# A change to a kernel

A Trainium2 kernel in Tile for eight cores. Each change is traced through the code before it is run; then its result is given, and at the end why.

## The inputs

From the reference program:

~~~python
kernel_name = 'mk_xattn_ffn_d1_seqx_r4_84614f'
~~~

The reference program's inputs, by name, type and shape, before any split over the cores:

~~~text
x: bfloat16 [8, 512, 512]
ctx_512: bfloat16 [8, 64, 128]
L0_xattn_Wq: bfloat16 [512, 512]
L0_xattn_Wkv_expand: bfloat16 [1024, 128]
L0_xattn_Wout: bfloat16 [512, 512]
L0_ffn_router_w: bfloat16 [8, 512]
L0_ffn_wg: bfloat16 [8, 512, 256]
L0_ffn_wu: bfloat16 [8, 512, 256]
L0_ffn_wd: bfloat16 [8, 256, 512]
L0_ffn_sg_w: bfloat16 [512, 256]
L0_ffn_sg_b: bfloat16 [256]
L0_ffn_su_w: bfloat16 [512, 256]
L0_ffn_su_b: bfloat16 [256]
L0_ffn_sd_w: bfloat16 [256, 512]
L0_ffn_sd_b: bfloat16 [512]
~~~

## The kernel

This version passes the check below.

~~~python
import concourse.bass as bass
import concourse.tile as tile
from concourse import mybir
from concourse.libnrt import PhysicalAddress, get_dma_mask_from_physical, logical_to_physical_core_id
from concourse.masks import make_identity
BF = mybir.dt.bfloat16
F32 = mybir.dt.float32
U32 = mybir.dt.uint32
ALU = mybir.AluOpType
ACT = mybir.ActivationFunctionType
AX = mybir.AxisListType
EXPERTS = 8
NEG = -1.0e30
def input_shard_spec():
    cores = ("core_a", "core_b", "hbm")
    return {"x": (cores, None, None), "ctx_512": (cores, None, None)}
def kernel(tc, ins, outs):
    nc = tc.nc
    ins = {k: v[:] for k, v in ins.items()}
    out = outs[0][:]
    ctxs = []
    def pool(cm):
        p = cm.__enter__()
        ctxs.append(cm)
        return p
    const = pool(tc.sbuf_pool(name="const", bufs=1))
    work = pool(tc.sbuf_pool(name="work", bufs=2))
    small = pool(tc.sbuf_pool(name="small", bufs=4))
    ps = pool(tc.psum_pool(name="ps", bufs=8))
    def bank(shape, dt=F32):
        return ps.tile(shape, dt, name="bank", tag="bank")
    xt = const.tile([128, 4, 512], BF, name="xt")
    ctxT = const.tile([128, 2, 64], BF, name="ctxT")
    wkvT = const.tile([128, 1, 1024], BF, name="wkvT")
    wqT = const.tile([128, 4, 512], BF, name="wqT", tag="wqT")
    woT = const.tile([128, 4, 512], BF, name="woT")
    for c in (0, 1):
        nc.sync.dma_start(out=xt[:, c, :], in_=ins["x"][0, c * 128:(c + 1) * 128, :])
    nc.sync.dma_start_transpose(out=wqT[:], in_=ins["L0_xattn_Wq"])
    nc.sync.dma_start_transpose(out=wkvT[:], in_=ins["L0_xattn_Wkv_expand"])
    nc.sync.dma_start_transpose(out=ctxT[:, 0:1, :], in_=ins["ctx_512"][0])
    for c in (2, 3):
        nc.sync.dma_start(out=xt[:, c, :], in_=ins["x"][0, c * 128:(c + 1) * 128, :])
    nc.sync.dma_start_transpose(out=woT[:], in_=ins["L0_xattn_Wout"])
    rw_n = const.tile([8, 512], BF, name="rw_n")
    nc.sync.dma_start(out=rw_n[:], in_=ins["L0_ffn_router_w"])
    NE = EXPERTS + 1
    wgA = const.tile([128, NE, 4, 256], BF, name="wgA")
    wuA = const.tile([128, NE, 4, 256], BF, name="wuA")
    wdA = const.tile([128, NE, 2, 512], BF, name="wdA")
    wg, wu, wd = ([w[:, e] for e in range(NE)] for w in (wgA, wuA, wdA))
    sgb = const.tile([128, 2], BF, name="sgb")
    sub = const.tile([128, 2], BF, name="sub")
    sdb = const.tile([128, 512], BF, name="sdb")
    for e in [8] + list(range(8)):
        g_s = ins["L0_ffn_sg_w"] if e == 8 else ins["L0_ffn_wg"][e]
        u_s = ins["L0_ffn_su_w"] if e == 8 else ins["L0_ffn_wu"][e]
        d_s = ins["L0_ffn_sd_w"] if e == 8 else ins["L0_ffn_wd"][e]
        nc.sync.dma_start(out=wg[e][:], in_=g_s.rearrange("(c p) i -> p c i", p=128))
        nc.sync.dma_start(out=wu[e][:], in_=u_s.rearrange("(c p) i -> p c i", p=128))
        nc.sync.dma_start(out=wd[e][:], in_=d_s.rearrange("(c p) h -> p c h", p=128))
        if e == 8:
            with nc.allow_non_contiguous_dma("bias columns"):
                nc.sync.dma_start(out=sgb[:], in_=ins["L0_ffn_sg_b"].rearrange("(c p) -> p c", p=128))
                nc.sync.dma_start(out=sub[:], in_=ins["L0_ffn_su_b"].rearrange("(c p) -> p c", p=128))
            nc.sync.dma_start(out=sdb[:], in_=ins["L0_ffn_sd_b"].rearrange("(a h) -> a h", a=1).to_broadcast([128, 512]))
    E = mybir.EngineType
    ctxs.append(tc.manual_schedule(engines={E.PE, E.Activation, E.DVE, E.Pool}))
    ctxs[-1].__enter__()
    ident = const.tile([128, 128], BF, name="ident")
    make_identity(nc, ident[:])
    half = const.tile([128, 1], F32, name="half")
    nc.gpsimd.memset(half[:], -0.5)
    junk = const.tile([128, 512], BF, name="junk")
    warm = const.tile([128, 512], BF, name="warm")
    nc.vector.memset(warm[:], 0.0)
    kbd = const.tile([128, 4, 4, 64], BF, name="kbd")
    nc.vector.memset(kbd[:], 0.0)
    vbd = const.tile([128, 8, 66], BF, name="vbd")
    nc.vector.memset(vbd[:], 0.0)
    mrow = const.tile([128, 512], BF, name="mrow")
    nc.vector.memset(mrow[:], 0.0)
    mask_t = const.tile([128, 8, 64], BF, name="mask_t")
    nc.gpsimd.memset(mask_t[:], 0.0)
    nc.gpsimd.affine_select(out=mask_t[:], in_=mask_t[:], compare_op=ALU.is_ge, fill=NEG, base=0,
                            pattern=[[0, 8], [-1, 64]], channel_multiplier=1)
    sel = const.tile([128, 8, 2, 64], BF, name="sel")
    nc.gpsimd.memset(sel[:], 0.0)
    nc.gpsimd.memset(vbd[0:64, :, 64:65], 1.0)
    nc.gpsimd.memset(vbd[64:128, :, 65:66], 1.0)
    def mm(o, l, r, start=True, stop=True):
        nc.tensor.matmul(o, lhsT=l, rhs=r, start=start, stop=stop)
    wb = bank([128, 512])
    for i in range(9):
        mm(wb[:], warm[:, 0:128], warm[:])
    def ln_bn(src):
        st = small.tile([128, 6], F32, name="st")
        nc.vector.bn_stats(out=st[:], in_=src)
        return st
    def ln_stats(src, st=None, neg=None):
        st = st or ln_bn(src)
        mv = small.tile([128, 2], F32, name="mv")
        nc.vector.bn_aggr(out=mv[:], in_=st[:])
        rs = small.tile([128, 1], F32, name="rs")
        nc.vector.tensor_scalar_add(rs[:], mv[:, 1:2], 1e-5)
        if neg is not None:
            nc.gpsimd.tensor_scalar_mul(neg[:], mv[:, 0:1], -1.0)
        nc.gpsimd.tensor_tensor(out=rs[:], in0=rs[:], in1=half[:], op=ALU.pow)
        return mv, rs
    def ln_norm(src, dst, s):
        nc.vector.tensor_scalar(out=dst, in0=src, scalar1=s[0][:, 0:1], scalar2=s[1][:], op0=ALU.subtract, op1=ALU.mult)
    def ln_sum_act(src):
        sm = small.tile([128, 1], F32, name="sm")
        nc.scalar.activation(junk[:], src, ACT.Identity, accum_out=sm[:])
        nm = small.tile([128, 1], F32, name="nm")
        nc.gpsimd.tensor_scalar_mul(nm[:], sm[:], -1.0 / 512)
        return nm
    def ln_sq_act(src, nm):
        sq = small.tile([128, 1], F32, name="sq")
        nc.scalar.activation(junk[:], src, ACT.Square, bias=nm[:], accum_out=sq[:])
        nc.gpsimd.tensor_scalar(out=sq[:], in0=sq[:], scalar1=1.0 / 512, scalar2=1e-5, op0=ALU.mult, op1=ALU.add)
        nc.gpsimd.tensor_tensor(out=sq[:], in0=sq[:], in1=half[:], op=ALU.pow)
        return sq
    def ln_norm_act(src, dst, nm, rs):
        nb = small.tile([128, 1], F32, name="nb")
        nc.gpsimd.tensor_tensor(out=nb[:], in0=nm[:], in1=rs[:], op=ALU.mult)
        nc.scalar.activation(dst, src, ACT.Identity, bias=nb[:], scale=rs[:])
    def tpose(src, n=4):
        tp = bank([128, 4, 128], BF)
        for h in range(n):
            nc.tensor.transpose(tp[:, h, :], src(h), ident[:])
        return tp
    vec, act = nc.vector.tensor_copy, nc.scalar.copy
    SL, SP, NT = 56, 64, 96
    xhT = const.tile([128, 4, 512], BF, name="xhT")
    xh = [const.tile([128, 512], BF, name=f"xh{c}", tag=f"xh{c}") for c in range(4)]
    qT = const.tile([128, 4, 512], BF, name="qT", tag="qT")
    pT = const.tile([128, 8, 512], BF, name="pT", tag="pT")
    anT = const.tile([128, 4, 512], BF, name="anT")
    x1 = const.tile([128, 4, 512], F32, name="x1")
    x2 = const.tile([128, 4, 512], BF, name="x2")
    x2T = const.tile([128, 4, 512], BF, name="x2T")
    s1, s2, nmax, ans, opb, stb, shb, avb, scb, qpb, gub = ({} for _ in range(11))
    def xh_t(c, eng):
        tp = tpose(lambda h: xh[c][:, h * 128:(h + 1) * 128])
        eng(xhT[:, :, c * 128:(c + 1) * 128], tp[:])
    def xh_n(c):
        ln_norm(xt[:, c, :], xh[c][:], s1[c])
    def tk(hf):
        return slice(hf * 256, hf * 256 + 256)
    def q_part(hf, i, o):
        if o == 0:
            qpb[hf, i] = bank([128, 2, 256])
        oc = 2 * i + o
        for h in range(4):
            mm(qpb[hf, i][:, o, :], wqT[:, h, oc * 128:(oc + 1) * 128], xhT[:, h, tk(hf)], h == 0, h == 3)
    def q_out(hf, i, eng):
        eng(qT[:, 2 * i:2 * i + 2, tk(hf)], qpb.pop((hf, i))[:])
    def q_mm(hf, i, eng):
        q_part(hf, i, 0)
        q_part(hf, i, 1)
        q_out(hf, i, eng)
    def q_chunk(c, ocs, eng=None):
        if ocs[0] == 0:
            qpb[c] = bank([128, 4, 128])
        for oc in ocs:
            for h in range(4):
                mm(qpb[c][:, oc, :], wqT[:, h, oc * 128:(oc + 1) * 128], xhT[:, h, c * 128:(c + 1) * 128], h == 0, h == 3)
        if eng:
            eng(qT[:, :, c * 128:(c + 1) * 128], qpb.pop(c)[:])
    def scores(c, hf):
        if hf == 0:
            nmax[c] = small.tile([128, 16], BF, name="nmax")
        sp = bank([128, 8, 64])
        flat = sp[:].rearrange("p a b -> p (a b)")
        for o in range(2):
            oc = 2 * hf + o
            mm(flat[:, o * 256:(o + 1) * 256], qT[:, oc, c * 128:(c + 1) * 128],
               kbd[:, oc].rearrange("p a b -> p (a b)"), o == 0, (o == 1 and c > 0))
        if c == 0:
            mm(flat, ident[:], mask_t[:].rearrange("p a b -> p (a b)"), False, True)
        scb[c, hf] = sp
    def s_max(c, hf):
        sp = scb.pop((c, hf))
        nc.vector.tensor_reduce(out=nmax[c][:, 8 * hf:8 * hf + 8], in_=sp[:], axis=AX.X, op=ALU.max, negate=True)
    def nmax_t(hf, eng):
        tp = bank([16, 2, 128], BF)
        for j in range(2):
            nc.tensor.transpose(tp[:, j, :], nmax[2 * hf + j][:], ident[:])
        eng(mrow[0:16, tk(hf)], tp[:].rearrange("p a b -> p (a b)"))
    def st_main(hf, k):
        sp = stb[hf, k] = bank([128, 2, 256])
        for j in range(2):
            mm(sp[:, j, :], kbd[:, k, 2 * j:2 * j + 2, :].rearrange("p a b -> p (a b)"), qT[:, k, tk(hf)], j == 0, False)
    def st_fin(hf, k):
        sp = stb.pop((hf, k))
        for j in range(2):
            mm(sp[:, j, :], sel[:, 2 * k + j].rearrange("p a b -> p (a b)"), mrow[:, tk(hf)], False, j == 1)
        nc.scalar.activation(pT[:, 2 * k:2 * k + 2, tk(hf)], sp[:], ACT.Exp)
    def av_mm(c, hf):
        ap_ = avb[c, hf] = bank([128, 4, 66])
        for g in range(4):
            mm(ap_[:, g, :], pT[:, 4 * hf + g, c * 128:(c + 1) * 128], vbd[:, 4 * hf + g, :])
    def av_dv(c0, hf):
        rcs = [small.tile([128, 4, 2], F32, name="rc") for _ in range(2)]
        for j in range(2):
            nc.vector.reciprocal(rcs[j][:], avb[c0 + j, hf][:, :, 64:66])
        for j in range(2):
            an = small.tile([128, 4, 2, 32], BF, name="an")
            nc.vector.tensor_tensor(out=an[:], in0=avb.pop((c0 + j, hf))[:, :, 0:64].rearrange("p g (j d) -> p g j d", j=2),
                                    in1=rcs[j][:].unsqueeze(3).to_broadcast([128, 4, 2, 32]), op=ALU.mult)
            ans[c0 + j, hf] = an[:].rearrange("p g j d -> p (g j d)")
    def av(c0, hf):
        av_mm(c0, hf)
        av_mm(c0 + 1, hf)
        av_dv(c0, hf)
    def an_t(c, hf, eng):
        tp = bank([128, 2, 128], BF)
        for o in range(2):
            nc.tensor.transpose(tp[:, o, :], ans[c, hf][:, o * 128:(o + 1) * 128], ident[:])
        eng(anT[:, 2 * hf:2 * hf + 2, c * 128:(c + 1) * 128], tp[:])
    def o_mm(c):
        op_ = opb[c] = bank([128, 512])
        if c < 2:
            mm(op_[:], ident[:], xt[:, c, :], True, False)
        for o in range(4):
            mm(op_[:], anT[:, o, c * 128:(c + 1) * 128], woT[:, o, :], c >= 2 and o == 0, o == 3)
        if c >= 2:
            nc.vector.tensor_tensor(out=x1[:, c, :], in0=op_[:], in1=xt[:, c, :], op=ALU.add)
    def o_stats(c):
        s2[c] = ln_stats(opb[c][:] if c < 2 else x1[:, c, :])
    def o_norm(c):
        ln_norm(x1[:, c, :], x2[:, c, :], s2[c])
    def x1_copy(c):
        act(x1[:, c, :], opb[c][:])
    def x1_bias(c):
        nc.gpsimd.tensor_tensor(out=x1[:, c, :], in0=x1[:, c, :], in1=sdb[:], op=ALU.add)
    def x2_t(c, eng):
        tp = tpose(lambda h: x2[:, c, h * 128:(h + 1) * 128])
        eng(x2T[:, :, c * 128:(c + 1) * 128], tp[:])
    lpb, msk, comb, lgs = {}, {}, {}, {}
    def rout(hf):
        lpb[hf] = bank([128, 2, 8])
        for j in range(2):
            c = 2 * hf + j
            for h in range(4):
                mm(lpb[hf][:, j, :], x2T[:, h, c * 128:(c + 1) * 128], rwT[:, h, :], h == 0, h == 3)
    def top2(hf):
        lg = lpb[hf]
        top = small.tile([128, 2, 8], F32, name="top")
        idx = small.tile([128, 2, 8], U32, name="idx")
        for j in range(2):
            nc.vector.max(out=top[:, j, :], in_=lg[:, j, :])
        for j in range(2):
            nc.vector.max_index(out=idx[:, j, :], in_max=top[:, j, :], in_values=lg[:, j, :])
        m0 = small.tile([128, 2, 8], F32, name="m0")
        m1 = small.tile([128, 2, 8], F32, name="m1")
        msk[hf] = small.tile([128, 2, 8], BF, name="msk")
        comb[hf] = small.tile([128, 2, 8], BF, name="comb")
        i8 = iota8[:].unsqueeze(1).to_broadcast([128, 2, 8])
        nc.vector.tensor_tensor(out=m0[:], in0=i8, in1=idx[:, :, 0:1].to_broadcast([128, 2, 8]), op=ALU.is_equal)
        nc.vector.tensor_tensor(out=m1[:], in0=i8, in1=idx[:, :, 1:2].to_broadcast([128, 2, 8]), op=ALU.is_equal)
        nc.vector.tensor_tensor(out=msk[hf][:], in0=m0[:], in1=m1[:], op=ALU.add)
    posms = const.tile([128, 4, 8], BF, name="posms")
    P = [const.tile([128, SP, 8], BF, name=f"P{c}", tag=f"xh{c}") for c in range(4)]
    Wa = const.tile([128, 4, 2, 8, 32], BF, name="Wa")
    def prefix(hf):
        pp = bank([128, 24])
        mm(pp[:, 0:16], tri[:], msk[hf][:].rearrange("p c e -> p (c e)"), True, False)
        mm(pp[:, 16:24], triK[:], msk[hf][:, 1, :], False, False)
        mm(pp[:, 16:24], onesK[:], msk[hf][:, 0, :], False, True)
        nc.vector.scalar_tensor_tensor(out=posms[:, 2 * hf:2 * hf + 2, :], in0=msk[hf][:], scalar=-200.0,
                                       in1=pp[:, 0:16].rearrange("p (c e) -> p c e", c=2), op0=ALU.mult, op1=ALU.add)
        posm1 = posms[:, 2 * hf + 1, :]
        nc.vector.scalar_tensor_tensor(out=posm1, in0=pp[:, 16:24], scalar=-1024.0 * NT, in1=posm1, op0=ALU.add, op1=ALU.max)
    def onehot(c):
        nc.vector.tensor_tensor(out=P[c][:], in0=(iota_s, iota_r)[c % 2][:], in1=posms[:, c, :].unsqueeze(1).to_broadcast([128, SP, 8]),
                                op=ALU.is_equal)
    def combs(hf):
        nc.vector.tensor_tensor(out=comb[hf][:], in0=msk[hf][:], in1=lpb[hf][:], op=ALU.mult)
    def overs(hf):
        nc.vector.scalar_tensor_tensor(out=over[:, 2 * hf:2 * hf + 2, :], in0=posms[:, 2 * hf:2 * hf + 2, :],
                                       scalar=float(SL - 200), in1=msk[hf][:], op0=ALU.is_ge, op1=ALU.mult)
    def weigh(hf):
        for j in range(2):
            c = 2 * hf + j
            nc.gpsimd.tensor_tensor(out=Wa[:, c].rearrange("t w e s -> t w s e"), in0=P[c][:].rearrange("t (w s) e -> t w s e", w=2),
                                    in1=comb[hf][:, j, :].unsqueeze(1).unsqueeze(1).to_broadcast([128, 2, 32, 8]), op=ALU.mult)
    over = const.tile([128, 4, 8], BF, name="over")
    cover = const.tile([128, 8, 4], F32, name="cover")
    ones_c = const.tile([128, 1], BF, name="ones_c")
    flag = const.tile([1, 1], mybir.dt.int32, name="flag")
    def overflow_sum():
        fb = bank([1, 32])
        mm(fb[:], ones_c[:], over[:].rearrange("p c e -> p (c e)"))
        nc.vector.tensor_reduce(out=flag[:], in_=fb[:], axis=AX.X, op=ALU.max)
    def overflow_experts():
        _, (n,) = nc.values_load_multi_w_load_instructions(
            flag[0:1, 0:1], engines=(E.PE, E.Activation, E.DVE, E.Pool, E.SP), min_val=0, max_val=128, bass_reorder=False)
        with tc.If(n > 0):
            for hf in range(2):
                nc.vector.tensor_tensor(out=cover[:, :, 2 * hf:2 * hf + 2].rearrange("p e c -> p c e"),
                                        in0=over[:, 2 * hf:2 * hf + 2, :], in1=comb[hf][:], op=ALU.mult)
            hd = const.tile([128, 3, 512], BF, name="hd", tag="pT")
            gp = bank([128, 512])
            up = bank([128, 512])
            with tc.For_i(0, EXPERTS, 1) as e:
                for ic in range(2):
                    for b, w in ((gp, wgA), (up, wuA)):
                        for h in range(4):
                            mm(b[:], w[:, bass.ds(e, 1), h, ic * 128:(ic + 1) * 128].rearrange("p a i -> p (a i)"), x2T[:, h, :],
                               h == 0, h == 3)
                    nc.scalar.activation(hd[:, 2, :], gp[:], ACT.Silu)
                    nc.vector.tensor_tensor(out=hd[:, ic, :], in0=up[:], in1=hd[:, 2, :], op=ALU.mult)
                for c in range(4):
                    yb = (gp, up)[c % 2]
                    for ic in range(2):
                        mm(yb[:], hd[:, ic, c * 128:(c + 1) * 128],
                           wdA[:, bass.ds(e, 1), ic, :].rearrange("p a i -> p (a i)"), ic == 0, ic == 1)
                    nc.vector.scalar_tensor_tensor(out=x1[:, c, :], in0=yb[:],
                                                   scalar=cover[:, bass.ds(e, 1), c:c + 1].rearrange("p a c -> p (a c)"),
                                                   in1=x1[:, c, :], op0=ALU.mult, op1=ALU.add)
    sbf = const.tile([128, 4], F32, name="sbf")
    hs = const.tile([128, 2, 512], BF, name="hs")
    def sh_mm(hf, ic, parts=(0, 1)):
        if 0 in parts:
            shb[hf, ic] = bank([128, 2, 256])
        gp = shb[hf, ic]
        for b in parts:
            for h in range(4):
                mm(gp[:, b, :], (wg, wu)[b][8][:, h, ic * 128:(ic + 1) * 128], x2T[:, h, tk(hf)], h == 0, h == 3)
    def sh_act(hf, ic):
        gp = shb.pop((hf, ic))
        sg = work.tile([128, 256], BF, name="sgs")
        nc.scalar.activation(sg[:], gp[:, 0, :], ACT.Silu, bias=sbf[:, ic:ic + 1])
        nc.vector.scalar_tensor_tensor(out=hs[:, ic, tk(hf)], in0=gp[:, 1, :], scalar=sbf[:, 2 + ic:3 + ic], in1=sg[:],
                                       op0=ALU.add, op1=ALU.mult)
    XgT = [const.tile([128, 4, 8, NT], BF, name=f"XgT{h}") for h in range(2)]
    hT = [const.tile([128, 2, 8, NT], BF, name=f"hT{h}") for h in range(2)]
    WT = const.tile([128, 4, 4, 128], BF, name="WT", tag="qT")
    Y = const.tile([128, 2, 3, 2, 512], BF, name="Y")
    def dispatch(hf, eh, engs):
        es = slice(4 * eh, 4 * eh + 4)
        for h in range(4):
            bk = bank([128, 4, NT])
            for c, lo, hi in ((0, 0, SL), (1, NT - SL, SL), (1, SL, NT)):
                r0 = c * (NT - SP)
                if hi > lo:
                    mm(bk[:, :, lo:hi].rearrange("p e s -> p s e"), x2[:, 2 * hf + c, h * 128:(h + 1) * 128],
                       P[2 * hf + c][:, lo - r0:hi - r0, es], c == 0, hi == NT)
            engs[h](XgT[hf][:, h, es, :], bk[:])
    def gu_mm(hf, p, k):
        b, w = gub[hf, p, k] = bank([128, 2, 2, NT]), (wg, wu)[k]
        for j in range(2):
            for ic in range(2):
                for h in range(4):
                    mm(b[:, j, ic, :], w[2 * p + j][:, h, ic * 128:(ic + 1) * 128],
                       XgT[hf][:, h, 2 * p + j], h == 0, h == 3)
    def gu_act(hf, p):
        sg = work.tile([128, 2, 2, NT], BF, name="sg")
        nc.scalar.activation(sg[:], gub[hf, p, 0][0][:], ACT.Silu)
        nc.vector.tensor_tensor(out=hT[hf][:, :, 2 * p:2 * p + 2, :].rearrange("q i j n -> q j i n"),
                                in0=gub[hf, p, 1][0][:], in1=sg[:], op=ALU.mult)
    def gate_up(hf, p):
        gu_mm(hf, p, 0)
        gu_mm(hf, p, 1)
        gu_act(hf, p)
    def down(hf, k, q, eng, lo=0, hi=512):
        down_y(hf, k, q, eng, lo, hi, down_mm(hf, k, q, lo, hi))
    def down_y(hf, k, q, eng, lo, hi, yb):
        eng(Y[:, hf, k, q, lo:hi], yb[:])
    def down_mm(hf, k, q, lo=0, hi=512):
        yb = bank([128, hi - lo])
        for ic in range(2):
            for j in range(4):
                mm(yb[32 * j:32 * j + 32, :], hT[hf][:, ic, 4 * q + j, 32 * k:32 * k + 32], wd[4 * q + j][:, ic, lo:hi], ic == 0, ic == 1)
        return yb
    def w_t(c, eng):
        tp = bank([128, 4, 128], BF)
        for i in range(4):
            nc.tensor.transpose(tp[:, i, :], Wa[:, c, i // 2, 4 * (i % 2):4 * (i % 2) + 4, :].rearrange("t e s -> t (e s)"), ident[:])
        eng(WT[:, c], tp[:])
    pieces = [(0, 0, 512), (1, 0, 512), (2, 0, 256), (3, 0, 256), (2, 256, 512), (3, 256, 512)]
    res = [const.tile([128, hi - lo], BF, name=f"res{i}") for i, (c, lo, hi) in enumerate(pieces)]
    obs = {}
    def comb_grp(i, g, stop=False):
        c, lo, hi = pieces[i]
        mm(obs[i][:], WT[:, c, g, :], Y[:, c // 2, c % 2 + g // 2, g % 2, lo:hi], False, stop)
    def comb_a(i):
        c, lo, hi = pieces[i]
        obs[i] = bank([128, hi - lo])
        for ic in range(2):
            mm(obs[i][:], hs[:, ic, c * 128:(c + 1) * 128], wd[8][:, ic, lo:hi], ic == 0, False)
        for g in range(3):
            comb_grp(i, g)
    def comb_b(i):
        c, lo, hi = pieces[i]
        comb_grp(i, 3, True)
        nc.vector.tensor_tensor(out=res[i][:], in0=obs[i][:], in1=x1[:, c, lo:hi], op=ALU.add)
    s1[0] = ln_stats(xt[:, 0, :])
    st1 = ln_bn(xt[:, 1, :])
    xh_n(0)
    s1[1] = ln_stats(xt[:, 1, :], st1)
    nc.gpsimd.memset(sel[0:16], 1.0)
    nc.gpsimd.affine_select(out=sel[0:16], in_=sel[0:16], compare_op=ALU.is_equal, fill=0.0, base=0,
                            pattern=[[-2, 8], [-1, 2], [0, 64]], channel_multiplier=1)
    nc.gpsimd.affine_select(out=sel[64:128], in_=sel[64:128], compare_op=ALU.is_ge, fill=NEG, base=0,
                            pattern=[[0, 8], [0, 2], [-1, 64]], channel_multiplier=1)
    nc.gpsimd.tensor_copy(mrow[64:128, 0:64], ident[64:128, 64:128])
    xh_t(0, vec)
    xh_n(1)
    nc.gpsimd.tensor_copy(ctxT[:, 1, :], ctxT[:, 0, :])
    q_chunk(0, (0,))
    xh_t(1, vec)
    q_chunk(0, (1,))
    kp = bank([128, 4, 64])
    for c in range(4):
        mm(kp[:, c, :], wkvT[:, 0, c * 128:(c + 1) * 128], ctxT[:, 0, :])
    for j in range(4):
        nc.scalar.mul(kbd[32 * j:32 * j + 32, :, j, :], kp[32 * j:32 * j + 32, :, :], float(32 ** -0.5))
    q_chunk(0, (2, 3), vec)
    q_chunk(1, (0, 1, 2, 3), act)
    nm2 = small.tile([128, 1], F32, name="nm")
    s1[2] = ln_stats(xt[:, 2, :], neg=nm2)
    nb2 = small.tile([128, 1], F32, name="nb")
    nc.gpsimd.tensor_tensor(out=nb2[:], in0=nm2[:], in1=s1[2][1][:], op=ALU.mult)
    nm3 = ln_sum_act(xt[:, 3, :])
    nc.scalar.activation(xh[2][:], xt[:, 2, :], ACT.Identity, bias=nb2[:], scale=s1[2][1][:])
    for hf in range(2):
        scores(0, hf)
        s_max(0, hf)
    rs3 = ln_sq_act(xt[:, 3, :], nm3)
    for hf in range(2):
        scores(1, hf)
        s_max(1, hf)
    iota8 = const.tile([128, 8], F32, name="iota8")
    nc.gpsimd.iota(iota8[:], pattern=[[1, 8]], base=0, channel_multiplier=0, allow_small_or_imprecise_dtypes=True)
    tri = const.tile([128, 128], BF, name="tri")
    nc.gpsimd.memset(tri[:], 1.0)
    nc.gpsimd.affine_select(out=tri[:], in_=tri[:], compare_op=ALU.is_ge, fill=0.0, base=-1,
                            pattern=[[1, 128]], channel_multiplier=-1)
    iota_s = const.tile([128, SP, 8], BF, name="iota_s")
    nc.gpsimd.iota(iota_s[:], pattern=[[1, SP], [0, 8]], base=-200, channel_multiplier=0,
                   allow_small_or_imprecise_dtypes=True)
    nc.gpsimd.memset(iota_s[:, SL:, :], -250.0)
    iota_r = const.tile([128, SP, 8], BF, name="iota_r")
    nc.gpsimd.iota(iota_r[:], pattern=[[-1, SP], [0, 8]], base=SP - 1 - 200, channel_multiplier=0,
                   allow_small_or_imprecise_dtypes=True)
    nc.gpsimd.memset(iota_r[:, 0:SP - SL, :], -250.0)
    triK = const.tile([128, 128], BF, name="triK")
    nc.gpsimd.tensor_scalar_mul(triK[:], tri[:], 1024.0)
    onesK = const.tile([128, 128], BF, name="onesK")
    nc.gpsimd.memset(onesK[:], 1024.0)
    nc.gpsimd.memset(ones_c[:], 1.0)
    nc.gpsimd.tensor_copy(sbf[:, 0:2], sgb[:])
    nc.gpsimd.tensor_copy(sbf[:, 2:4], sub[:])
    vp = bank([128, 512])
    mm(vp[:], ctxT[:].rearrange("p a b -> p (a b)"), wkvT[:, 0, 512:1024])
    st_main(0, 0)
    st_main(0, 1)
    st_main(0, 2)
    st_main(0, 3)
    rwT = const.tile([128, 4, 8], BF, name="rwT")
    tpr = bank([128, 4, 8], BF)
    for h in range(4):
        nc.tensor.transpose(tpr[:, h, :], rw_n[:, h * 128:(h + 1) * 128], ident[0:8, 0:8])
    nmax_t(0, vec)
    xh_t(2, act)
    vv = vp[:].rearrange("p (g j d) -> p g j d", g=8, j=2)
    for j in range(2):
        vec(vbd[64 * j:64 * j + 64, :, 32 * j:32 * j + 32], vv[64 * j:64 * j + 64, :, j, :])
    nc.vector.tensor_scalar(out=xh[3][:], in0=xt[:, 3, :], scalar1=nm3[:], scalar2=rs3[:], op0=ALU.add, op1=ALU.mult)
    for k in range(3):
        st_fin(0, k)
    xh_t(3, vec)
    nc.vector.tensor_copy(rwT[:], tpr[:])
    st_fin(0, 3)
    av(0, 0)
    q_part(1, 0, 0)
    av(0, 1)
    q_part(1, 0, 1)
    q_out(1, 0, act)
    an_t(0, 0, act)
    an_t(1, 0, act)
    an_t(0, 1, vec)
    an_t(1, 1, act)
    scores(2, 0)
    scores(3, 0)
    s_max(2, 0)
    s_max(3, 0)
    o_mm(0)
    o_stats(0)
    x1_copy(0)
    o_mm(1)
    o_stats(1)
    x1_copy(1)
    q_mm(1, 1, act)
    o_norm(0)
    o_norm(1)
    st_main(1, 0)
    st_main(1, 1)
    x2_t(0, act)
    scores(2, 1)
    s_max(2, 1)
    x2_t(1, act)
    scores(3, 1)
    s_max(3, 1)
    st_main(1, 2)
    st_main(1, 3)
    rout(0)
    nmax_t(1, act)
    top2(0)
    sh_mm(0, 0, (0,))
    st_fin(1, 0)
    st_fin(1, 1)
    prefix(0)
    st_fin(1, 2)
    st_fin(1, 3)
    onehot(0)
    onehot(1)
    combs(0)
    weigh(0)
    sh_mm(0, 0, (1,))
    dispatch(0, 0, (vec, vec, act, act))
    av_mm(2, 0)
    av_mm(3, 0)
    dispatch(0, 1, (vec, act, vec, act))
    av_dv(2, 0)
    dsilu = small.tile([128, 1], F32, name="dsilu")
    nc.scalar.activation(dsilu[:], half[:], ACT.Silu)
    gu_mm(0, 0, 0)
    av_mm(2, 1)
    av_mm(3, 1)
    av_dv(2, 1)
    gu_mm(0, 0, 1)
    for hf in range(2):
        an_t(2, hf, act)
        an_t(3, hf, act)
    gu_act(0, 0)
    sh_act(0, 0)
    sh_mm(0, 1)
    o_mm(2)
    o_stats(2)
    o_mm(3)
    o_norm(2)
    o_stats(3)
    gu_mm(0, 1, 0)
    gu_mm(0, 1, 1)
    o_norm(3)
    gu_act(0, 1)
    gu_mm(0, 2, 0)
    x2_t(2, act)
    sh_act(0, 1)
    gu_mm(0, 2, 1)
    gu_act(0, 2)
    gu_mm(0, 3, 0)
    x2_t(3, act)
    gu_mm(0, 3, 1)
    rout(1)
    top2(1)
    gu_act(0, 3)
    overs(0)
    sh_mm(1, 0)
    prefix(1)
    onehot(2)
    onehot(3)
    combs(1)
    overs(1)
    x1_bias(0)
    x1_bias(1)
    weigh(1)
    x1_bias(2)
    x1_bias(3)
    sh_mm(1, 1)
    w_t(0, act)
    sh_act(1, 0)
    sh_act(1, 1)
    dispatch(1, 0, (act, vec, act, vec))
    overflow_sum()
    down(0, 0, 0, act)
    down(0, 1, 0, vec)
    down(0, 2, 0, act)
    down(0, 0, 1, vec)
    dispatch(1, 1, (act, vec, act, vec))
    w_t(1, vec)
    y11 = down_mm(0, 1, 1)
    y21 = down_mm(0, 2, 1)
    overflow_experts()
    down_y(0, 1, 1, act, 0, 512, y11)
    down_y(0, 2, 1, vec, 0, 512, y21)
    gate_up(1, 0)
    comb_a(0)
    comb_b(0)
    comb_a(1)
    comb_b(1)
    gate_up(1, 1)
    w_t(2, act)
    gate_up(1, 2)
    w_t(3, vec)
    gate_up(1, 3)
    for k in range(3):
        down(1, k, 0, (act, vec, act)[k], 0, 256)
    down(1, 0, 1, vec, 0, 256)
    down(1, 1, 1, act, 0, 256)
    comb_a(2)
    comb_b(2)
    down(1, 2, 1, act, 0, 256)
    comb_a(3)
    comb_b(3)
    for k in range(2):
        down(1, k, 0, act, 256, 512)
        down(1, k, 1, vec, 256, 512)
    comb_a(4)
    comb_b(4)
    down(1, 2, 0, act, 256, 512)
    down(1, 2, 1, vec, 256, 512)
    comb_a(5)
    comb_b(5)
    recv = [const.tile([128, 7, hi - lo], BF, name=f"recv{i}") for i, (c, lo, hi) in enumerate(pieces)]
    NP = len(pieces)
    with tc.collective(replica_groups=[list(range(8))], shared_outs=[r[:] for r in recv], sems=NP + 1) as cc:
        for arm in tc.SwitchCoreId([mybir.EngineType.Pool, mybir.EngineType.SP], n=128):
            rank = arm.logical % 8
            root = arm.logical - rank
            dst = logical_to_physical_core_id(root, arm.node_id_4)
            if rank == 0:
                cc.wait_entry_barrier(synchronizes=[recv[0][:]])
                total = 0
                for r in range(1, 8):
                    src = logical_to_physical_core_id(root + r, arm.node_id_4)
                    total += get_dma_mask_from_physical(src, int(arm) % 128).bit_count()
                for i, (c, lo, hi) in enumerate(pieces):
                    nc.sync.dma_start(out=out[0, c * 128:(c + 1) * 128, lo:hi], in_=res[i][:])
                    cc.wait_inc(cc.sems[i], total, acquire=[recv[i][:]])
                    nc.sync.dma_start(out=out[1:8, c * 128:(c + 1) * 128, lo:hi].rearrange("r p h -> p r h"), in_=recv[i][:])
            else:
                pa = PhysicalAddress.from_phys(dst, node_id=arm.node_id_4)
                mask = get_dma_mask_from_physical(int(arm) % 128, dst)
                for i in range(NP):
                    cc.remote_dma(recv[i][:, rank - 1, :], res[i][:], remote_sem=cc.sems[i], local_sem=cc.sems[NP], pid=pa.pnc,
                                  routing_id=pa.rid, dma_engine_mask=mask)
                cc.wait_inc(cc.sems[NP], NP * mask.bit_count(), acquire_for_writing=[r[:] for r in res], block_collective=True)
    for cm in reversed(ctxs):
        cm.__exit__(None, None, None)
~~~

## The check

Each version is built for the chip and then run in the instruction-level simulator with its race detector on. The run must end, and the outputs must be finite and agree with the reference within bounds. A version can fail by a data race, a semaphore race, a deadlock, NaN or inf, wrong values, a read of memory that it has not written, or a refusal by the build. The simulator fills memory that was never written with NaN and refuses most reads of bytes that still belong to an earlier tile. Tile gives a tile its slot at its first write; tiles of one tag take their slots in the order in which the code first writes them, while other ready work may be reordered; a deadlock over slots is found when the kernel is built.

## Change 1, to the kernel above

~~~diff
--- before.py
+++ after.py
@@ -489,14 +489,15 @@
     s_max(2, 0)
     s_max(3, 0)
     o_mm(0)
-    o_stats(0)
+    nm0 = small.tile([128, 1], F32, name="nm")
+    s2[0] = ln_stats(opb[0][:], neg=nm0)
     x1_copy(0)
+    ln_norm_act(opb[0][:], x2[:, 0, :], nm0, s2[0][1])
     o_mm(1)
     o_stats(1)
+    q_mm(1, 1, act)
+    o_norm(1)
     x1_copy(1)
-    q_mm(1, 1, act)
-    o_norm(0)
-    o_norm(1)
     st_main(1, 0)
     st_main(1, 1)
     x2_t(0, act)
~~~

### Trace

1. The diff has one hunk.
   - `o_stats(0)` becomes `nm0 = small.tile(..., name="nm")` plus `ln_stats(opb[0][:], neg=nm0)`. It touches small tags nm, st, mv and rs, and the bank of `opb[0]`.
   - `ln_norm_act(opb[0][:], x2[:, 0, :], nm0, s2[0][1])` is added after `x1_copy(0)`. It touches small tag nb, the bank of `opb[0]` and `x2[:, 0, :]`.
   - `o_norm(0)` is removed.
   - `q_mm(1, 1, act)` and `o_norm(1)` now stand before `x1_copy(1)`, where they stood after it. This touches `x1[:, 1, :]`, `x2[:, 1, :]` and the bank of `opb[1]`.

2. Is the new arithmetic for chunk 0 right? `ln_stats` with `neg` issues `nc.gpsimd.tensor_scalar_mul(neg[:], mv[:, 0:1], -1.0)`, so nm0 = -mean. `rs` is (var + 1e-5) to the power -0.5. `ln_norm_act` forms nb = nm0·rs, and ScalarE evaluates Identity(rs·src + nb) = (src − mean)·rs. This is what `o_norm(0)` computed. The same form serves chunk 2 through `nb2`.

3. Are the operands legal? The Pool instructions read mv, nm0, rs and half, all in SBUF, so no PSUM operand reaches Pool. ScalarE reads `opb[0]`, a [128, 512] fp32 PSUM bank, and writes bf16 into SBUF; bias and scale are [128, 1] fp32. These are all allowed, and the write is not into PSUM, so the four-byte rule does not apply.

4. Do the small slots suffice? Tag nm has `nm2`, the tile inside `ln_sum_act` (`nm3`) and `nm0`: three tiles in four slots. Tag nb has `nb2` and the new one: two in four. The st, mv and rs tiles keep their number and order.

5. Can the longer hold on the bank of `opb[0]` stop the tensor queue? Its last reader is now the ScalarE normalise, which waits for bn_stats, bn_aggr, the add and two Pool steps, all of them written before `o_mm(1)`. Nothing in that chain needs a bank that is allocated later. On in-order engines the release therefore arrives, and no cycle forms here.

6. What of `x2[:, 0, :]` and its reader? `x2_t(0, act)` comes after the new activation, and Tile records that write, so the transpose waits for it. `dispatch` reads the same bytes later still.

7. Who writes `x1[:, 1, :]` before `o_norm(1)`? The body is `ln_norm(x1[:, c, :], x2[:, c, :], s2[c])`, so with c = 1 VectorE reads `x1[:, 1, :]` as in0. The writers of x1 are:
   - `x1_copy(c)`, called with 0 and 1;
   - `o_mm(c)` under `if c >= 2`, for chunks 2 and 3;
   - `x1_bias`, much later;
   - the overflow block, later still.

   For chunk 1 the only first writer is `x1_copy(1)`: `act(x1[:, c, :], opb[c][:])`.

8. In the new text the order is `o_mm(1)`, `o_stats(1)`, `q_mm(1, 1, act)`, `o_norm(1)`, `x1_copy(1)`. `o_stats(1)` reads `opb[1]`, since `opb[c][:] if c < 2`, so the statistics are good. `o_norm(1)` does not read `opb[1]`. It reads the SBUF chunk that the next line will fill. Could Tile still place the copy first? Dependencies follow the traced order: the read comes first and the write after it, so the recorded edge is write-after-read and the copy waits for the normalise. The order is therefore certain, and it is the wrong one.

9. What do those bytes hold? x1 is a const tile, bufs=1, with its own default tag; its slot was taken when `x1_copy(0)` wrote chunk 0. That write covers elements 0 to 511 of each partition, whereas chunk 1 is elements 512 to 1023. No shared tag such as `xh{c}`, "qT" or "pT" feeds x1, and no memset touches it. The bytes were never written, so the simulator's NaN fill is what VectorE would take in.

10. Where would it spread? (NaN − mean)·rs lands in `x2[:, 1, :]`, then through `x2_t(1, act)` into x2T, and on to `rout(0)`, the router top2 and the experts. The unwritten read comes before all of that.

11. Remaining place: the order of `q_mm(1, 1, act)` against `o_norm(1)` and the x1 copy changes only ScalarE queue positions. `qpb[1, 1]` is written, copied out by `q_out` and popped within that call, so no fault is found there.

12. Weighing: the chunk 0 rewrite closes in every respect. The moved `x1_copy(1)` makes `o_norm(1)` read 512 fp32 values per partition that nothing has written, on every schedule. No race or cycle is met before it. The expected first failure is the read of never-written memory; NaN is its consequence, and the nearest alternative name for the same fault.

Verdict before the run: it reads memory that it has not written, or goes out of bounds (chance of passing: 2 in 100).

### Result

The version read memory that it had not written, or went out of bounds.

~~~text
concourse.bass_interp.WorkerFailure: Worker process crashed during simulation: 1 (exit code 1), 2 (exit code 1), 3 (exit code 1), 4 (exit code 1), 5 (exit code 1), 6 (exit code 1), 7 (exit code 1), 8 (exit code 1)
Worker 1 raised RuntimeError: Attempt to read data for sbuf tensor x1_202 (id: 35) accessed memory that's uninitialized
(The other workers' errors are in this exception's `raised`, and on stderr.)
~~~

## Trying a fix

Step 9 holds the fault: the uninitialized `x1_202` is the tile `x1`, whose elements 512 to 1023 `o_norm(1)` reads before `x1_copy(1)` fills them. Chunk 1 must be normalised from `opb[1]`, which already holds the values and keeps the new order.

~~~diff
--- before.py
+++ after.py
@@ -497,5 +497,5 @@
     o_stats(1)
     q_mm(1, 1, act)
-    o_norm(1)
+    ln_norm(opb[1][:], x2[:, 1, :], s2[1])
     x1_copy(1)
     st_main(1, 0)
~~~

The VectorE normalise takes its one tensor input from PSUM, with the same fp32 values that the copy would have given, so no unwritten byte is read. `x1_copy(1)` was already the last reader of that bank, so its hold does not lengthen, and `q_mm(1, 1, act)` needs one more of eight banks while few are live. The remaining risk is a slot cycle or a chunk 0 rounding difference that the first fault hid; both look small. Chance of passing: 93 in 100.

The patched version passed the check.

The pass confirms that chunk 1's normalise no longer reads unwritten bytes in the simulator; the patched version was not run on a chip. The patch cures the fault and gives up nothing of the change: `q_mm(1, 1, act)` and the normalise still stand before `x1_copy(1)`. Moving `x1_copy(1)` back before `o_norm(1)` would also mend it, at the price of that part of the new order.

## Why change 1 failed

The deciding rule is that Tile takes dependencies from the traced order: a read waits only for writes already traced, and a write placed later must wait for the read. It comes from Tile's dependency tracking. Before the change, `x1_copy(1)` stood ahead of `o_norm(1)` and gave the read its producer.

A chip would be harmed too (not run): it would normalise leftover SBUF bytes with chunk 1's mean and scale, and the wrong rows would reach the router and the experts.

The trace in hindsight. The forecast was right. Steps 7 to 9 decided it. Step 5 miscounts: the ScalarE normalise waits for three Pool instructions (the negated mean, the power and the product `nb`), not two; all three are written before `o_mm(1)`, so its conclusion stands. The result settles that the read was refused as uninitialized before any NaN was reported. The patched version keeps `nm0`, the `neg=nm0` statistics and `ln_norm_act` on `opb[0]` where the change put them, and leaves `q_mm(1, 1, act)` in its new place; it passed the check with them.

To carry over. When a change reorders calls to helper functions, open each moved helper and check which buffer it reads: here the statistics read the PSUM bank, but the normalise read the SBUF copy that the change had moved after it.
